# A change to a kernel

A Trainium2 kernel in raw Bass. Each change is traced through the code before it is run; then its result is given, and at the end why.

## The inputs

From the reference program:

~~~python
kernel_name = 'mk_macaron_d1_jaxref_r8_615368'
_drawn_inputs = setup_inputs
def setup_inputs(seed: int=0):
    np.random.seed(seed)
    _w = jnp.asarray
    def _L0_attn_setup():
        import jax, jax.numpy as jnp
        import numpy as np
        EPS = 1e-05
        NUM_HEADS = 16
        FEATURE_DIM = 16
        CHUNK = 64
        def _phi(x):
            f = x.shape[-1]
            return (x[..., :, None] * x[..., None, :]).reshape(*x.shape[:-1], f * f)
        key = jax.random.key(seed)
        ks = jax.random.split(key, 5)
        b, l, d = (4, 256, 128)
        h, f = (NUM_HEADS, FEATURE_DIM)
        hd = d // h
        scale = 0.02
        return {'hidden_states': jax.random.normal(ks[0], (b, l, d), jnp.float32), 'Wq': jax.random.normal(ks[1], (d, h * f), jnp.float32) * scale, 'Wk': jax.random.normal(ks[2], (d, h * f), jnp.float32) * scale, 'Wv': jax.random.normal(ks[3], (d, h * hd), jnp.float32) * scale, 'Wo': jax.random.normal(ks[4], (h * hd, d), jnp.float32) * scale}
    _L0_attn_in = _L0_attn_setup()
    def _L0_ffn_setup():
        import jax, jax.numpy as jnp
        import numpy as np
        K = 2
        CAP_FACTOR = 1.25
        key = jax.random.key(seed)
        ks = jax.random.split(key, 6)
        B, T, C, H, E = (8, 256, 128, 512, 8)
        return {'x': jax.random.normal(ks[0], (B, T, C), dtype=jnp.float32), 'Wr': jax.random.normal(ks[1], (C, E), dtype=jnp.float32) * 0.02, 'W1': jax.random.normal(ks[2], (E, C, H), dtype=jnp.float32) * 0.02, 'b1': jax.random.normal(ks[3], (E, H), dtype=jnp.float32) * 0.02, 'W2': jax.random.normal(ks[4], (E, H, C), dtype=jnp.float32) * 0.02, 'b2': jax.random.normal(ks[5], (E, C), dtype=jnp.float32) * 0.02}
    _L0_ffn_in = _L0_ffn_setup()
    _d = {'L0_attn_hidden_states': _L0_attn_in['hidden_states'], 'L0_attn_Wq': _L0_attn_in['Wq'], 'L0_attn_Wk': _L0_attn_in['Wk'], 'L0_attn_Wv': _L0_attn_in['Wv'], 'L0_attn_Wo': _L0_attn_in['Wo'], 'L0_ffn_Wr': _L0_ffn_in['Wr'], 'L0_ffn_W1': _L0_ffn_in['W1'], 'L0_ffn_b1': _L0_ffn_in['b1'], 'L0_ffn_W2': _L0_ffn_in['W2'], 'L0_ffn_b2': _L0_ffn_in['b2']}
    _x0 = _d['L0_attn_hidden_states']
    _d['L0_attn_hidden_states'] = jax.random.normal(jax.random.fold_in(jax.random.key(seed), 1), (8, 256, 128), dtype=_x0.dtype)
    del _x0
    return _d
def setup_inputs(seed=0):
    import zlib
    import numpy as np
    out = dict(_drawn_inputs(seed))
    spreads = {}
    factors = {'L0_attn_Wq': 6.404,
     'L0_attn_Wk': 6.228,
     'L0_attn_Wv': 4.762,
     'L0_attn_Wo': 4.704,
     'L0_ffn_Wr': 4.659,
     'L0_ffn_W1': 5.232,
     'L0_ffn_b1': 8.0,
     'L0_ffn_W2': 4.298,
     'L0_ffn_b2': 8.0}
    for name, (base, spread) in spreads.items():
        noise = np.random.default_rng([zlib.crc32(name.encode()), seed]).standard_normal(out[name].shape)
        drawn = base * np.exp(spread * noise) if base else spread * noise
        out[name] = jnp.asarray(drawn.astype(out[name].dtype))
    for name, factor in factors.items():
        out[name] = (out[name] * factor).astype(out[name].dtype)
    return out
~~~

## The kernel

This version passes the check below. Parts that the changes do not touch are left out, as marked.

~~~python
import concourse.bass as bass
from concourse import mybir
from contextlib import ExitStack
P = 128
B, T, C = 8, 256, 128
E, HID, K_TOP = 8, 512, 2
CAP = int(T / E * 1.25)
HEADS, F, HD = 16, 16, C // 16
TT = T // P
NT = B * TT
GB = 4
NG = B // GB
GT = GB * TT
SLOTS = E * CAP
KT = 3
SP_ = KT * P
GS = GB * CAP
HC = HID // P
NP = B // 2
PT = 2 * T
PTT = 2 * TT
LN_RING = 4
VW = 32
W1_RING = 7
LN_EPS = 1e-5
DEN_EPS = 1e-5
BIG = 1e30
HEAD_ORDER = [0, 2, 4, 6, 1, 3, 5, 7, 8, 10, 12, 14, 9, 11, 13, 15]
A_RING = 6
MISC = ("bt", "xt", "lg", "ps", "ot", "pw", "dph", "dpl", "yt", "cb", "qk", "v", "ox", "oT", "wo")
def weave(main, *sides):
    behind = [[] for _ in main]
    for start, every, stages in sides:
        for j, stage in enumerate(stages):
            behind[min(int(start + j * every), len(main) - 1)].append(stage)
    out = []
    for entry, extra in zip(main, behind):
        out += entry + extra
    return out
def stage_order():
    def norm(which, pair):
        return [("ln1", which, pair), ("ln2", which, pair)]
    def choose(l, g):
        return [("lg", l, g), ("c1", l, g), ("c2", l, g), ("sm", l, g), ("ps", l, g)]
    def spread(l, g):
        return [("ot", l, g, i) for i in range(GB)] + [("pw", l, g)]
    def dispatch(l, g):
        return [(kind, l, g, i) for i in range(GB) for kind in ("dph", "dpl")]
    def combine(l, g):
        yt, cb = ([(kind, l, g, i) for i in range(GB)] for kind in ("yt", "cb"))
        return [yt[0], yt[1], yt[2], cb[0], yt[3], cb[1], cb[2], cb[3]]
    def heads(p):
        return [("qk", p, w, c) for w in range(2) for c in range(2)]
    def experts(l, g):
        main = [[("up", l, g, 0)]]
        for e in range(E):
            if e + 1 < E:
                main.append([("up", l, g, e + 1)])
            main.append([("down", l, g, e)])
        return main
    order = [("bt",)]
    order += [("ln1", 0, 0), ("ln1", 0, 1), ("ln2", 0, 0), ("xt", 0, 0), ("ln2", 0, 1), ("xt", 0, 1)]
    order += choose(0, 0) + spread(0, 0) + [("ln1", 0, 2), ("ln1", 0, 3)] + dispatch(0, 0)
    order += weave(experts(0, 0), (0, 1, [("ln2", 0, 2), ("ln2", 0, 3)]), (2, 1, [("xt", 0, 2), ("xt", 0, 3)]),
                   (4, 1, choose(0, 1)), (10, .7, spread(0, 1)), (13, .4, dispatch(0, 1)))
    order += weave(experts(0, 1), (0, .8, combine(0, 0)), (6, 1, norm(1, 0)), (7, 1, [("xt", 1, 0)]), (8, 1, heads(0)),
                   (8, 1, norm(1, 1)), (12, 1, [("ld", 0), ("v", 0), ("v", 1), ("xt", 1, 1)]))
    main = []
    for n in range(B * HEADS // 2):
        main.append([("sc",) + divmod(n, HEADS // 2)])
        if n >= 3 and n % 2:
            b, q = divmod((n - 3) // 2, HEADS // 4)
            main[-1] += [("av", b, q)] + ([("xe", b, q // 2)] if q % 2 else [])
    sides = [(0, 1, [("ld", 1)]), (0, 1, heads(1)), (4, 1, [("v", 2), ("v", 3)]), (0, 1, combine(0, 1)),
             (6, 1, norm(1, 2)), (9, 1, [("xt", 1, 2)]), (10, 2, heads(2)), (10, 1, norm(1, 3)),
             (20, 1, [("xt", 1, 3)]), (22, 2, heads(3))]
    for b in range(B):
        if b >= 2:
            sides.append((8 * (b - 1) - 1, 1, [("ld", b)]))
        if b >= 4:
            sides.append((8 * (b - 3) + 2, 1, [("v", b)]))
        if b < B - 1:
            sides.append((8 * (b + 1) + 3, 2, [("ox", b), ("oT", b), ("wo", b)]))
    sides += [(25, 1, norm(2, 0)), (28, 1, [("xt", 2, 0)]), (40, 1, norm(2, 1)), (43, 1, [("xt", 2, 1)]),
              (44, 1, choose(1, 0)), (49, 1, spread(1, 0)), (55, 1, dispatch(1, 0)), (56, 1, norm(2, 2))]
    order += weave(main, *sides)
    order += [("av", B - 1, HEADS // 4 - 1), ("xe", B - 1, 1)]
    order += weave(experts(1, 0), (0, 1, [("ox", B - 1), ("oT", B - 1), ("wo", B - 1)]), (1, 1, [("xt", 2, 2)]),
                   (2, 1, norm(2, 3)), (5, 1, [("xt", 2, 3)]), (6, 1, choose(1, 1)), (11, .5, spread(1, 1)),
                   (13, .4, dispatch(1, 1)))
    order += weave(experts(1, 1), (0, .8, combine(1, 0)))
    order += combine(1, 1)
    return order
def macaron_program(nc, x_in, wq_in, wk_in, wv_in, wo_in, wr_in, w1_in, b1_in, w2_in, b2_in, out):
    f32, f16, i32 = mybir.dt.float32, mybir.dt.float16, mybir.dt.int32
    ALU, ACT, AX = mybir.AluOpType, mybir.ActivationFunctionType, mybir.AxisListType
    ORDER = stage_order()
    nth, seen, count_of = {}, {}, {}
    item = {}
    for s in ORDER:
        nth[s] = seen.get(s[0], 0)
# ... lines 102 to 105 left out
    def before(stage, kind):
        return count_of[stage].get(kind, 0)
    ctx = ExitStack()
    with ctx:
        def sb(name, shape, dt=f32):
            return ctx.enter_context(nc.sbuf_tensor(name, shape, dt))
        def sem(name):
            return ctx.enter_context(nc.semaphore(name))
# ... lines 114 to 123 left out
        lg = sb("lg", [P, GT, E])
# ... lines 125 to 136 left out
        oh = sb("oh", [P, GT, SP_], f16)
# ... lines 138 to 140 left out
        xe = sb("xe", [P, 2, 2, E, GS], f16)
# ... lines 142 to 149 left out
        wsm = sb("wsm", [P, 2, 8 + 3 * 256 - 128], f16)
        wo = sb("wo", [P, C])
        qk16 = sb("qk16", [P, 2, 2, 2, PT], f16)
        stack = sb("stack", [P, 2, 2, HEADS, T], f16)
        amat = sb("amat", [P, A_RING, 2, T + P])
        wsml = amat[:, 0, :, :].rearrange("p h c -> p (h c)")[:, 0:648]
# ... lines 156 to 166 left out
        ones16 = sb("ones16", [P, P], f16)
# ... lines 168 to 172 left out
        psS = ctx.enter_context(nc.psum_tensor("psS", [P, 4, 512], f32))
        psY = ctx.enter_context(nc.psum_tensor("psY", [P, 2, 512], f32))
        psM = ctx.enter_context(nc.psum_tensor("psM", [P, 2, 512], f32))
        scr = nc.dram_tensor("qk_parts", [NP, 2, 2, HEADS * F, PT], f16, kind="Internal").ap()
        x_loaded = [sem(f"x_loaded{c}") for c in range(4)]
        wr_loaded, wqkv_loaded = sem("wr_loaded"), sem("wqkv_loaded")
        bias_loaded = sem("bias_loaded")
        w1_loaded = [sem(f"w1_loaded{c}") for c in range(E)]
        w2_loaded = [sem(f"w2_loaded{c}") for c in range(E)]
        wo_loaded = sem("wo_loaded")
        eps_made, consts_made = sem("eps_made"), sem("consts_made")
        zeros_made = sem("zeros_made")
        wsm_hi, wsm_split = sem("wsm_hi"), sem("wsm_split")
        w1_hi, w1_split = sem("w1_hi"), sem("w1_split")
        bank_ready = [sem(f"bank_ready{c}") for c in range(2)]
        bank_taken = [sem(f"bank_taken{c}") for c in range(2)]
        var_ready, std_ready, x_split = sem("var_ready"), sem("std_ready"), sem("x_split")
        diff_ready, exp_ready = sem("diff_ready"), sem("exp_ready")
        sel_ready, prob_split, oh_ready = sem("sel_ready"), sem("prob_split"), sem("oh_ready")
        h_ready, h_taken = sem("h_ready"), sem("h_taken")
# ... lines 193 to 196 left out
        stack_loaded = [sem(f"stack_loaded{c}") for c in range(2)]
# ... lines 198 to 201 left out
        def wait_ready(eng, stage):
            k = item[stage]
            eng.wait_ge(bank_ready[k % 2], k // 2 + 1)
        def wait_taken(eng, stage):
            k = item[stage]
            eng.wait_ge(bank_taken[k % 2], k // 2 + 1)
        def bank(stage):
            return psM[:, item[stage] % 2, :]
        def bank16(stage):
            return bank(stage).bitcast(f16)
        def taken(stage):
            return bank_taken[item[stage] % 2]
        def token_parts(which, p):
            if which == 1:
                return xa[:, :, :, :], xTa[:, :, :, :]
            q = slice(PTT * (p % 2), PTT * (p % 2 + 1))
            return xf[:, p // 2, :, q, :], xTf[:, :, q, :]
        def parity(l, g):
            return (l * NG + g) % 2
        WR, WQ, WV = slice(0, 8), (8, 264), 520
        block = ctx.enter_context(nc.Block())
        @block.sync
        def _(sp):
            for c in range(4):
                sp.dma_start(x[:, 4 * c:4 * c + 4, :],
                             x_in[2 * c:2 * c + 2].rearrange("b (t p) c -> p (b t) c", p=P)).then_inc(x_loaded[c], 16)
                if c == 0:
                    sp.dma_start(wsml[:, WR], wr_in).then_inc(wr_loaded, 16)
                    sp.dma_start(bias_rows[0:E * HC, :], b1_in.rearrange("e (h c) -> (e h) c", c=P)).then_inc(bias_loaded, 16)
                    sp.dma_start(bias_rows[E * HC:, :], b2_in).then_inc(bias_loaded, 16)
            sp.dma_start(wsml[:, 8:264], wq_in).then_inc(wqkv_loaded, 16)
            sp.dma_start(wsml[:, 264:520], wk_in).then_inc(wqkv_loaded, 16)
            sp.dma_start(wsml[:, 520:648], wv_in).then_inc(wqkv_loaded, 16)
            sp.dma_start(wo[:, :], wo_in).then_inc(wo_loaded, 16)
            for e in range(E):
                if e >= W1_RING:
                    sp.wait_ge(w1_split, e - W1_RING + 1)
                sp.dma_start(w1s[:, e % W1_RING, :], w1_in[e]).then_inc(w1_loaded[e], 16)
                sp.dma_start(w2[:, e, :, :], w2_in[e].rearrange("(h p) c -> p h c", p=P)).then_inc(w2_loaded[e], 16)
            n_stored = 0
            for s in ORDER:
                if s[0] == "qk":
                    _, p, w, c = s
                    wait_taken(sp, s)
                    sp.dma_start(scr[p, w, :, c * P:(c + 1) * P, :].rearrange("a r t -> r a t"),
                                 qk16[:, w, c, :, :]).then_inc(qk_stored[2 * w + c], 16)
                elif s[0] == "ld":
                    b = s[1]
                    p = b // 2
                    for c in range(4):
                        sp.wait_ge(qk_stored[c], 16 * (p + 1))
                    if b >= 2:
                        sp.wait_ge(s_ready, (b - 1) * HEADS // 2)
                    for w in range(2):
                        for r in range(4):
                            part = (r % 2) if w == 0 else (r // 2)
                            src = scr[p, w, part, :, (b % 2) * T:(b % 2 + 1) * T].rearrange("(h f) t -> f h t", f=F)
                            sp.dma_start(stack[r * F:(r + 1) * F, b % 2, w, :, :], src).then_inc(stack_loaded[b % 2], 16)
                elif s[0] == "cb" and s[1] == 1:
                    _, _, g, i = s
                    wait_taken(sp, s)
                    b = g * GB + i
                    sp.dma_start(out[b].rearrange("(t p) c -> p t c", p=P),
                                 x[:, TT * b:TT * b + TT, :]).then_inc(stored, 16)
                    n_stored += 1
            sp.wait_ge(stored, 16 * n_stored)
        @block.gpsimd
        def _(pool):
            steps = [0]
            def link(ins):
                steps[0] += 1
                ins.then_inc(pool_step, 1)
                pool.wait_ge(pool_step, steps[0])
            pool.memset(eps[:, :], LN_EPS).then_inc(eps_made, 1)
            pool.memset(ident16[:, :], 0.0)
            pool.memset(ones16[:, :], 1.0)
            pool.iota(iota_i[:, :], pattern=[[1, CAP]], base=1, channel_multiplier=0)
            pool.iota(rank_i[:, :, :], pattern=[[0, GT], [-1, E]], base=E, channel_multiplier=0)
            link(pool.memset(ident[:, :], 0.0))
            pool.affine_select(out=ident16[:, :], in_=ident16[:, :], pattern=[[-1, P]], compare_op=ALU.not_equal,
                               fill=1.0, base=0, channel_multiplier=1)
            pool.affine_select(out=ident[:, :], in_=ident[:, :], pattern=[[-1, P]], compare_op=ALU.not_equal,
                               fill=1.0, base=0, channel_multiplier=1)
            pool.affine_select(out=upper16[:, :], in_=ones16[:, :], pattern=[[1, P]], compare_op=ALU.is_gt,
                               fill=0.0, base=0, channel_multiplier=-1)
            pool.tensor_copy(iota[:, :], iota_i[:, :])
            pool.tensor_copy(rank[:, :, :], rank_i[:, :, :]).then_inc(consts_made, 1)
            pool.memset(oh[:, :, SLOTS:], 0.0)
            pm = pmask[:, :].rearrange("p (b k a e) -> p b k a e", b=GB, k=KT, a=2)
            link(pool.memset(pmask[:, :], 1.0))
            link(pool.affine_select(out=pm, in_=pm, pattern=[[0, GB], [P, KT], [0, 2], [-CAP, E]],
                                    compare_op=ALU.is_ge, fill=0.0, base=0, channel_multiplier=1))
            last = pool.affine_select(out=pm, in_=pm, pattern=[[0, GB], [-P, KT], [0, 2], [CAP, E]],
                                      compare_op=ALU.is_gt, fill=0.0, base=CAP, channel_multiplier=-1)
            last.then_inc(consts_made, 1)
            def split_small(n, cols):
                pool.wait_ge(wsm_hi, n)
                pool.tensor_tensor(wsm[:, 1, cols], wsml[:, cols], wsm[:, 0, cols], ALU.subtract).then_inc(wsm_split, 1)
            split_small(1, WR)
            for e in range(E):
                pool.wait_ge(w1_hi, e + 1)
                pool.tensor_tensor(w1[:, 1, e, :], w1s[:, e % W1_RING, :], w1[:, 0, e, :], ALU.subtract).then_inc(w1_split, 1)
            pool.memset(yT[:, :, :, SLOTS:], 0.0).then_inc(zeros_made, 1)
            split_small(2, slice(8, 648))
            pool.wait_ge(wsm_split, 2)
            link(pool.memset(stack[4 * F:, :, :, :, :], 0.0))
            link(pool.memset(vst[:, :, :, :, :], 0.0))
            pool.memset(vst[:, :, :, :, 2 * HD:2 * HD + 1], 1.0)
            pool.memset(vst[:, :, :, :, VW + 2 * HD + 1:VW + 2 * HD + 2], 1.0).then_inc(zeros_made, 1)
            for s in ORDER:
                if s[0] == "sc":
                    n = nth[s]
                    pool.wait_ge(s_taken, n + 1)
                    d = amat[:, n % A_RING, :, 0:2 * P].rearrange("p h (c t) -> p h c t", t=P)
                    pool.affine_select(out=d, in_=d, pattern=[[0, 2], [0, 2], [1, P]], compare_op=ALU.is_ge,
                                       fill=0.0, base=0, channel_multiplier=-1).then_inc(a_ready, 1)
        @block.scalar
        def _(act):
            act.wait_ge(eps_made, 1)
            act.activation(warm[:, :], eps[:, :], ACT.Sqrt)
            act.wait_ge(wr_loaded, 16)
            act.activation(wsm[:, 0, WR], wsml[:, WR], ACT.Copy).then_inc(wsm_hi, 1)
            def split_w1(e):
                act.wait_ge(w1_loaded[e], 16)
                act.activation(w1[:, 0, e, :], w1s[:, e % W1_RING, :], ACT.Copy).then_inc(w1_hi, 1)
            n_w1 = 0
            for s in ORDER:
                kind = s[0]
                n = nth[s]
                if kind == "ln1":
                    act.wait_ge(var_ready, n + 1)
                    act.activation(std[:, n % LN_RING, :], meanvar[:, n % LN_RING, :, 1], ACT.Sqrt,
                                   bias=eps[:, :]).then_inc(std_ready, 1)
                elif kind == "c1":
                    act.wait_ge(diff_ready, n + 1)
                    act.activation(lexp[:, :, :], ldiff[:, :, :], ACT.Exp).then_inc(exp_ready, 1)
                elif kind == "up":
                    _, l, g, e = s
                    if n >= 2:
                        act.wait_ge(y_ready, n - 1)
                    if n == 0:
                        wait_taken(act, ("bt",))
                    for c in range(HC):
                        if c % 2 == 0:
                            act.wait_ge(h_ready, 2 * n + c // 2 + 1)
                        ins = act.activation(hid[:, n % 2, c, :], psS[:, 2 * (n % 2) + c // 2, (c % 2) * GS:(c % 2 + 1) * GS],
                                             ACT.Relu, bias=biasT[:, e * HC + c:e * HC + c + 1])
                    ins.then_inc(h_taken, 1)
                elif kind == "down":
                    _, l, g, e = s
                    if n == 0:
                        act.wait_ge(zeros_made, 1)
                    act.wait_ge(y_ready, n + 1)
                    act.activation(yT[:, parity(l, g), :, e * CAP:(e + 1) * CAP],
                                   psY[:, n % 2, 0:GS].rearrange("p (b c) -> p b c", b=GB), ACT.Identity,
                                   bias=biasT[:, E * HC + e:E * HC + e + 1]).then_inc(y_taken, 1)
                elif kind == "yt":
                    i = s[3]
                    wait_taken(act, s)
                    act.activation(y16[:, 0, i, :], yp[:, n % 2, :], ACT.Copy).then_inc(yh_ready, 1)
                elif kind == "qk":
                    _, p, w, c = s
                    wait_ready(act, s)
                    if p:
                        act.wait_ge(qk_stored[2 * w + c], 16 * p)
                    act.activation(qk16[:, w, c, 0, :], bank(s), ACT.Copy, scale=F ** -0.5 if w == 0 else 1.0)\
                        .then_inc(qk_hi, 1)
                elif kind == "sc":
                    act.wait_ge(s_ready, n + 1)
                    if n >= A_RING:
                        act.wait_ge(av_done, (n - A_RING) // 2 + 1)
                    act.activation(amat[:, n % A_RING, :, :], psS[:, 2 * (n % 2):2 * (n % 2) + 2, 0:T + P], ACT.Square)\
                        .then_inc(s_taken, 1)
                elif kind == "oT":
                    wait_ready(act, s)
                    act.activation(oT[:, :], bank(s)[:, 0:T], ACT.Copy).then_inc(taken(s), 1)
                if s in (("ln1", 0, 1), ("c1", 0, 0), ("c2", 0, 0), ("sm", 0, 0), ("dph", 0, 0, 0)):
                    for _ in range(1 if s[0] == "ln1" else 2 if s[0] in ("c1", "c2") else 1):
                        split_w1(n_w1)
                        n_w1 += 1
                elif s == ("dph", 0, 0, 2):
                    split_w1(n_w1)
                    n_w1 += 1
                    act.wait_ge(wqkv_loaded, 48)
                    act.activation(wsm[:, 0, 8:648], wsml[:, 8:648], ACT.Copy).then_inc(wsm_hi, 1)
            assert n_w1 == E
        @block.vector
        def _(dve):
            steps = [0]
            def link(ins):
                steps[0] += 1
                ins.then_inc(dve_step, 1)
                dve.wait_ge(dve_step, steps[0])
            def over_experts(t):
                return t[:, :].unsqueeze(2).broadcast_to([P, GT, E])
            dve.wait_ge(consts_made, 1)
            for s in ORDER:
                kind = s[0]
                n = nth[s]
                if kind == "bt":
                    wait_ready(dve, s)
                    dve.tensor_copy(biasT[:, :], bank(s)[:, 0:E * HC + E]).then_inc(taken(s), 1)
                elif kind == "ln1":
                    _, which, p = s
                    if which == 0:
                        dve.wait_ge(x_loaded[p], 16)
                    else:
                        for b in (2 * p, 2 * p + 1):
                            wait_taken(dve, ("cb", 0, b // GB, b % GB) if which == 1 else ("wo", b))
                    for i in range(PTT):
                        ins = dve.bn_stats(stats[:, n % LN_RING, i, :], x[:, PTT * p + i, :])
# ... lines 413 to 461 left out
                elif kind == "sm":
# ... lines 463 to 467 left out
                    link(dve.tensor_copy(p16[:, :, 0, :], prob[:, :, :]))
                    dve.tensor_tensor(p16[:, :, 1, :], prob[:, :, :], p16[:, :, 0, :], ALU.subtract).then_inc(prob_split, 1)
                elif kind == "ps":
                    wait_ready(dve, s)
                    dve.scalar_tensor_tensor(out=key[:, :, :, :].rearrange("p a b e -> p (a b e)"),
                                             in0=bank(s)[:, 0:GT * E], scalar=1.0,
                                             in1=sel[:, :, :, :].rearrange("p a b e -> p (a b e)"),
                                             op0=ALU.add, op1=ALU.mult).then_inc(taken(s), 1)
                    wait_taken(dve, s)
                    for i in range(GB):
                        dve.tensor_tensor(
                            oh[:, TT * i:TT * i + TT, 0:SLOTS].rearrange("p a (e c) -> p a e c", e=E),
                            iota[:, :].unsqueeze(1).unsqueeze(1).broadcast_to([P, TT, E, CAP]),
                            key[:, :, i, :].unsqueeze(3).broadcast_to([P, TT, E, CAP]),
                            ALU.is_equal).then_inc(oh_ready, 1)
                elif kind == "pw":
                    _, l, g = s
                    if n == 0:
                        dve.wait_ge(consts_made, 2)
                    wait_ready(dve, s)
                    pm = yp[:, 0, 0:GB * KT * 2 * E]
                    if before(s, "yt"):
                        dve.wait_ge(yl_ready, before(s, "yt"))
                    dve.tensor_tensor(pm, bank(s)[:, 0:GB * KT * 2 * E], pmask[:, :], ALU.mult).then_inc(taken(s), 1)
                    wait_taken(dve, s)
                    link(dve.tensor_reduce(pslot[:, parity(l, g), :], pm.rearrange("p (s a) -> p s a", a=2 * E), AX.X, ALU.add))
                elif kind == "ot":
                    _, l, g, i = s
                    wait_ready(dve, s)
                    dve.tensor_copy(ohT[:, parity(l, g), i, :, :].rearrange("p k t -> p (k t)"),
                                    bank16(s)[:, 0:KT * T]).then_inc(taken(s), 1)
                elif kind in ("dph", "dpl"):
                    _, l, g, i = s
                    wait_ready(dve, s)
                    dve.tensor_copy(xe[:, parity(l, g), int(kind == "dpl"), :, i * CAP:(i + 1) * CAP],
                                    bank(s)[:, 0:SLOTS].rearrange("p (e c) -> p e c", e=E)).then_inc(taken(s), 1)
                elif kind == "yt":
                    _, l, g, i = s
                    wait_ready(dve, s)
                    if n >= 2:
                        dve.wait_ge(yl_ready, n - 1)
                    u = parity(l, g)
                    dve.tensor_tensor(yp[:, n % 2, :].rearrange("p (k c) -> p k c", k=KT),
                                      bank(s)[:, 0:SP_].rearrange("p (k c) -> p k c", k=KT),
                                      pslot[:, u, KT * i:KT * i + KT].unsqueeze(2).broadcast_to([P, KT, C]),
                                      ALU.mult).then_inc(taken(s), 1)
                    dve.wait_ge(yh_ready, n + 1)
                    dve.tensor_tensor(y16[:, 1, i, :], yp[:, n % 2, :], y16[:, 0, i, :], ALU.subtract).then_inc(yl_ready, 1)
                elif kind == "cb":
                    _, l, g, i = s
                    t = g * GT + TT * i
                    wait_ready(dve, s)
                    xt = x[:, t:t + TT, :].rearrange("p t c -> p (t c)")
                    dve.tensor_tensor(xt, bank(s)[:, 0:T], xt, ALU.add).then_inc(taken(s), 1)
                elif kind == "qk":
                    _, p, w, c = s
                    dve.wait_ge(qk_hi, n + 1)
                    dve.scalar_tensor_tensor(out=qk16[:, w, c, 1, :], in0=bank(s), scalar=F ** -0.5 if w == 0 else 1.0,
                                             in1=qk16[:, w, c, 0, :], op0=ALU.mult, op1=ALU.subtract).then_inc(taken(s), 1)
                elif kind == "v":
                    b = s[1]
# ... lines 529 to 532 left out
                    for a in range(2):
                        c0 = a * (VW + HD)
                        ins = dve.tensor_copy(vst[:, b % 4, :, :, c0:c0 + HD], v[:, :, :, a, :])
                    ins.then_inc(taken(s), 1)
                elif kind == "xe":
                    _, b, half = s
                    dve.wait_ge(av_done, 4 * b + 2 * half + 2)
                    dve.tensor_copy(xy[:, b % 2, half, :], psY[:, half, 0:T]).then_inc(xy_taken, 1)
                elif kind == "ox":
# ... lines 542 to 545 left out
                    dve.tensor_tensor(onorm[:, :, :].rearrange("p t (g a d) -> p (t g) a d", a=2, d=HD),
                                      r[:, :, 0:2 * HD].rearrange("p g (a d) -> p g a d", a=2),
                                      rden[:, :, :].unsqueeze(3).broadcast_to([P, 16, 2, HD]), ALU.mult).then_inc(taken(s), 1)
                elif kind == "wo":
                    b = s[1]
                    wait_ready(dve, s)
                    xt = x[:, TT * b:TT * b + TT, :].rearrange("p t c -> p (t c)")
                    dve.tensor_tensor(xt, bank(s)[:, 0:T], xt, ALU.add).then_inc(taken(s), 1)
        @block.tensor
        def _(pe):
            mm = pe.matmul
            def take_bank(stage):
                k = item[stage]
                if k >= 2:
                    pe.wait_ge(bank_taken[k % 2], k // 2)
            def three(dst, lhs, rhs):
                mm(dst, lhs(0), rhs(0), start=True, stop=False)
                mm(dst, lhs(0), rhs(1), start=False, stop=False)
                return mm(dst, lhs(1), rhs(0), start=False, stop=True)
            pe.wait_ge(consts_made, 1)
            for s in ORDER:
                kind = s[0]
                n = nth[s]
                if kind in MISC:
                    take_bank(s)
                    m = bank(s)
                last = None
                if kind == "bt":
                    pe.wait_ge(bias_loaded, 32)
                    nb = E * HC + E
                    last = pe.transpose(m[:, 0:nb], bias_rows[:, :], ident[0:nb, 0:nb])
                elif kind == "xt":
                    pe.wait_ge(x_split, nth[("ln2",) + s[1:]] + 1)
                    src = token_parts(*s[1:])[0]
                    m16 = bank16(s)
# ... lines 581 to 584 left out
                elif kind == "lg":
                    _, l, g = s
                    wait_taken(pe, ("xt", 2 * l, 2 * g))
                    wait_taken(pe, ("xt", 2 * l, 2 * g + 1))
                    if n == 0:
                        pe.wait_ge(wsm_split, 1)
                    for t in range(GT):
                        for a in range(2):
                            last = mm(m[:, t * 2 * E:(t + 1) * 2 * E], xTf[:, a, t, :], wsm[:, :, WR],
                                      start=(a == 0), stop=(a == 1))
                elif kind == "ps":
                    pe.wait_ge(sel_ready, n + 1)
                    w = GB * E
                    mm(m[:, 0:w], upper16[:, :], sel[:, 0, :, :], start=True, stop=True)
                    mm(m[:, w:2 * w], ones16[:, :], sel[:, 0, :, :], start=True, stop=False)
                    last = mm(m[:, w:2 * w], upper16[:, :], sel[:, 1, :, :], start=False, stop=True)
                elif kind == "ot":
                    i = s[3]
                    pe.wait_ge(oh_ready, n + 1)
                    m16 = bank16(s)
                    for k in range(KT):
                        for t in range(TT):
                            o = (k * TT + t) * P
                            last = pe.transpose(m16[:, o:o + P], oh[:, TT * i + t, k * P:(k + 1) * P], ident16[:, :])
                elif kind == "pw":
                    pe.wait_ge(prob_split, n + 1)
                    for i in range(GB):
                        for k in range(KT):
                            o = (i * KT + k) * 2 * E
                            for t in range(TT):
                                last = mm(m[:, o:o + 2 * E], oh[:, TT * i + t, k * P:(k + 1) * P],
                                          p16[:, TT * i + t, :, :], start=(t == 0), stop=(t == TT - 1))
                elif kind in ("dph", "dpl"):
                    i = s[3]
                    for t in range(TT):
                        last = mm(m[:, 0:SLOTS], xf[:, parity(*s[1:3]), int(kind == "dpl"), TT * i + t, :], oh[:, TT * i + t, 0:SLOTS],
                                  start=(t == 0), stop=(t == TT - 1))
                elif kind == "up":
                    _, l, g, e = s
                    u = parity(l, g)
                    if e == 0:
                        for i in range(GB):
                            wait_taken(pe, ("dph", l, g, i))
                            wait_taken(pe, ("dpl", l, g, i))
                    if n < E:
                        pe.wait_ge(w1_split, e + 1)
# ... lines 631 to 639 left out
                elif kind == "down":
# ... lines 641 to 646 left out
                    if before(s, "xe"):
                        pe.wait_ge(xy_taken, before(s, "xe"))
                    for c in range(HC):
                        ins = mm(psY[:, n % 2, 0:GS], w2[:, e, c, :], hid[:, n % 2, c, :], start=(c == 0), stop=(c == HC - 1))
                    ins.then_inc(y_ready, 1)
                elif kind == "yt":
                    _, l, g, i = s
                    pe.wait_ge(y_taken, nth[("down", l, g, E - 1)] + 1)
                    for k in range(KT):
                        last = pe.transpose(m[:, k * P:(k + 1) * P], yT[:, parity(l, g), i, k * P:(k + 1) * P], ident[:, :])
                elif kind == "cb":
                    _, l, g, i = s
                    pe.wait_ge(yl_ready, nth[("yt", l, g, i)] + 1)
                    for t in range(TT):
                        for k in range(KT):
# ... lines 662 to 664 left out
                elif kind == "qk":
                    _, p, w, c = s
                    wait_taken(pe, ("xt", 1, p))
                    if n == 0:
                        pe.wait_ge(wsm_split, 2)
                    o = WQ[w] + c * P
                    last = three(m, lambda a: wsm[:, a, o:o + P],
                                 lambda a: xTa[:, a, :, :].rearrange("p t c -> p (t c)"))
                elif kind == "v":
                    for t in range(TT):
                        last = three(m[:, t * P:(t + 1) * P], lambda a: xTa[:, a, TT * (s[1] % 2) + t, :], lambda a: wsm[:, a, WV:WV + C])
                elif kind == "sc":
                    _, b, pair = s
                    if pair == 0:
                        pe.wait_ge(stack_loaded[b % 2], 8 * 16 * (b // 2 + 1))
                        if b == 0:
                            pe.wait_ge(zeros_made, 2)
                    if n >= 2:
                        pe.wait_ge(s_taken, n - 1)
                    else:
                        pe.wait_ge(h_taken, before(s, "up"))
                    for j in range(2):
                        h = HEAD_ORDER[2 * pair + j]
                        d = psS[:, 2 * (n % 2) + j, :]
# ... lines 689 to 733 left out
INPUTS = ["L0_attn_hidden_states", "L0_attn_Wq", "L0_attn_Wk", "L0_attn_Wv", "L0_attn_Wo",
          "L0_ffn_Wr", "L0_ffn_W1", "L0_ffn_b1", "L0_ffn_W2", "L0_ffn_b2"]
def kernel(**inputs):
# ... lines 737 to 741 left out
    for name in INPUTS:
        a = np.ascontiguousarray(inputs[name])
        arrays[f"in_{name}"] = a
        args.append(nc.dram_tensor(f"in_{name}", a.shape, mybir.dt.from_np(a.dtype), kind="ExternalInput").ap())
    args.append(nc.dram_tensor("out", (B, T, C), mybir.dt.float32, kind="ExternalOutput").ap())
# ... lines 747 to 749 left out
~~~

## The check

Each version is built for the chip and then run in the instruction-level simulator with its race detector on. The run must end, and the outputs must be finite and agree with the reference within bounds. A version can fail by a data race, a semaphore race, a deadlock, NaN or inf, wrong values, a read of memory that it has not written, or a refusal by the build. The simulator fills memory that was never written with NaN and refuses most reads of bytes that still belong to an earlier tile. The race detector takes semaphore waits and drains, with what follows from them, as order. Queue order serves between TensorE's matmuls and transposes, except in the row-tile case below; on another engine it does not order a compute instruction's write after an earlier compute instruction's read, whatever the distance. It also counts as data races, when nothing orders them, two engines on one PSUM bank and 32-partition quadrant, reads included; two matmuls from different row tiles of one tiling mode into one bank and quadrant; and two Pool instructions in which different Q7 cores both read or both write the same 16 partitions, the cores being counted from each operand's start partition. A wait on an engine's compute instruction covers its earlier compute instructions. Most reads of SBUF or PSUM bytes last written under another tensor's name are refused, padding included.

## Change 1, to the kernel above

~~~diff
--- before.py
+++ after.py
@@ -22,6 +22,7 @@
 LN_RING = 4
 VW = 32
 W1_RING = 7
+WARM_UP = 64
 LN_EPS = 1e-5
 DEN_EPS = 1e-5
 BIG = 1e30
@@ -41,9 +42,9 @@
     def norm(which, pair):
         return [("ln1", which, pair), ("ln2", which, pair)]
     def choose(l, g):
-        return [("lg", l, g), ("c1", l, g), ("c2", l, g), ("sm", l, g), ("ps", l, g)]
+        return [("lg", l, g), ("c1", l, g), ("c2", l, g), ("ps", l, g)]
     def spread(l, g):
-        return [("ot", l, g, i) for i in range(GB)] + [("pw", l, g)]
+        return [("sm", l, g), ("pw", l, g)] + [("ot", l, g, i) for i in range(GB)]
     def dispatch(l, g):
         return [(kind, l, g, i) for i in range(GB) for kind in ("dph", "dpl")]
     def combine(l, g):
@@ -58,13 +59,12 @@
                 main.append([("up", l, g, e + 1)])
             main.append([("down", l, g, e)])
         return main
-    order = [("bt",)]
-    order += [("ln1", 0, 0), ("ln1", 0, 1), ("ln2", 0, 0), ("xt", 0, 0), ("ln2", 0, 1), ("xt", 0, 1)]
-    order += choose(0, 0) + spread(0, 0) + [("ln1", 0, 2), ("ln1", 0, 3)] + dispatch(0, 0)
-    order += weave(experts(0, 0), (0, 1, [("ln2", 0, 2), ("ln2", 0, 3)]), (2, 1, [("xt", 0, 2), ("xt", 0, 3)]),
-                   (4, 1, choose(0, 1)), (10, .7, spread(0, 1)), (13, .4, dispatch(0, 1)))
-    order += weave(experts(0, 1), (0, .8, combine(0, 0)), (6, 1, norm(1, 0)), (7, 1, [("xt", 1, 0)]), (8, 1, heads(0)),
-                   (8, 1, norm(1, 1)), (12, 1, [("ld", 0), ("v", 0), ("v", 1), ("xt", 1, 1)]))
+    order = [("bt",), ("ln1", 0, 0), ("ln1", 0, 1), ("ln2", 0, 0), ("xt", 0, 0), ("ln2", 0, 1), ("xt", 0, 1)]
+    order += choose(0, 0) + dispatch(0, 0)
+    order += weave(experts(0, 0), (0, .5, spread(0, 0)), (2, 1, norm(0, 2)), (4, 1, norm(0, 3)),
+                   (4, 2, [("xt", 0, 2), ("xt", 0, 3)]), (7, 1, choose(0, 1)), (11.5, .5, dispatch(0, 1)))
+    order += weave(experts(0, 1), (0, .5, spread(0, 1)), (1, .8, combine(0, 0)), (6, 1, norm(1, 0)), (9, 1, [("xt", 1, 0)]),
+                   (10, 1, heads(0)), (10, 1, norm(1, 1)), (14, 1, [("ld", 0), ("v", 0), ("v", 1), ("xt", 1, 1)]))
     main = []
     for n in range(B * HEADS // 2):
         main.append([("sc",) + divmod(n, HEADS // 2)])
@@ -82,13 +82,13 @@
         if b < B - 1:
             sides.append((8 * (b + 1) + 3, 2, [("ox", b), ("oT", b), ("wo", b)]))
     sides += [(25, 1, norm(2, 0)), (28, 1, [("xt", 2, 0)]), (40, 1, norm(2, 1)), (43, 1, [("xt", 2, 1)]),
-              (44, 1, choose(1, 0)), (49, 1, spread(1, 0)), (55, 1, dispatch(1, 0)), (56, 1, norm(2, 2))]
+              (44, 1, choose(1, 0)), (49, 1, dispatch(1, 0)), (57, 1, spread(1, 0)), (57, 1, norm(2, 2))]
     order += weave(main, *sides)
     order += [("av", B - 1, HEADS // 4 - 1), ("xe", B - 1, 1)]
     order += weave(experts(1, 0), (0, 1, [("ox", B - 1), ("oT", B - 1), ("wo", B - 1)]), (1, 1, [("xt", 2, 2)]),
-                   (2, 1, norm(2, 3)), (5, 1, [("xt", 2, 3)]), (6, 1, choose(1, 1)), (11, .5, spread(1, 1)),
-                   (13, .4, dispatch(1, 1)))
-    order += weave(experts(1, 1), (0, .8, combine(1, 0)))
+                   (2, 1, norm(2, 3)), (5, 1, [("xt", 2, 3)]), (7, 1, choose(1, 1)),
+                   (11.5, .5, dispatch(1, 1)))
+    order += weave(experts(1, 1), (0, .5, spread(1, 1)), (2, .8, combine(1, 0)))
     order += combine(1, 1)
     return order
 def macaron_program(nc, x_in, wq_in, wk_in, wv_in, wo_in, wr_in, w1_in, b1_in, w2_in, b2_in, out):
@@ -180,7 +180,7 @@
         w1_loaded = [sem(f"w1_loaded{c}") for c in range(E)]
         w2_loaded = [sem(f"w2_loaded{c}") for c in range(E)]
         wo_loaded = sem("wo_loaded")
-        eps_made, consts_made = sem("eps_made"), sem("consts_made")
+        eps_made, ones_made, consts_made = sem("eps_made"), sem("ones_made"), sem("consts_made")
         zeros_made = sem("zeros_made")
         wsm_hi, wsm_split = sem("wsm_hi"), sem("wsm_split")
         w1_hi, w1_split = sem("w1_hi"), sem("w1_split")
@@ -252,11 +252,9 @@
                         sp.wait_ge(qk_stored[c], 16 * (p + 1))
                     if b >= 2:
                         sp.wait_ge(s_ready, (b - 1) * HEADS // 2)
-                    for w in range(2):
-                        for r in range(4):
-                            part = (r % 2) if w == 0 else (r // 2)
-                            src = scr[p, w, part, :, (b % 2) * T:(b % 2 + 1) * T].rearrange("(h f) t -> f h t", f=F)
-                            sp.dma_start(stack[r * F:(r + 1) * F, b % 2, w, :, :], src).then_inc(stack_loaded[b % 2], 16)
+                    for w, r, part, np_ in ((0, 0, 0, 2), (0, 2, 0, 2), (1, 0, 0, 2), (1, 2, 1, 1), (1, 3, 0, 1)):
+                        src = scr[p, w, part:part + np_, :, (b % 2) * T:(b % 2 + 1) * T].rearrange("a (f h) t -> (a f) h t", f=F)
+                        sp.dma_start(stack[r * F:(r + np_) * F, b % 2, w, :, :], src).then_inc(stack_loaded[b % 2], 16)
                 elif s[0] == "cb" and s[1] == 1:
                     _, _, g, i = s
                     wait_taken(sp, s)
@@ -274,7 +272,7 @@
                 pool.wait_ge(pool_step, steps[0])
             pool.memset(eps[:, :], LN_EPS).then_inc(eps_made, 1)
             pool.memset(ident16[:, :], 0.0)
-            pool.memset(ones16[:, :], 1.0)
+            pool.memset(ones16[:, :], 1.0).then_inc(ones_made, 1)
             pool.iota(iota_i[:, :], pattern=[[1, CAP]], base=1, channel_multiplier=0)
             pool.iota(rank_i[:, :, :], pattern=[[0, GT], [-1, E]], base=E, channel_multiplier=0)
             link(pool.memset(ident[:, :], 0.0))
@@ -294,15 +292,19 @@
             last = pool.affine_select(out=pm, in_=pm, pattern=[[0, GB], [-P, KT], [0, 2], [CAP, E]],
                                       compare_op=ALU.is_gt, fill=0.0, base=CAP, channel_multiplier=-1)
             last.then_inc(consts_made, 1)
-            def split_small(n, cols):
-                pool.wait_ge(wsm_hi, n)
-                pool.tensor_tensor(wsm[:, 1, cols], wsml[:, cols], wsm[:, 0, cols], ALU.subtract).then_inc(wsm_split, 1)
-            split_small(1, WR)
+            pool.wait_ge(wsm_hi, 1)
+            pool.tensor_tensor(wsm[:, 1, WR], wsml[:, WR], wsm[:, 0, WR], ALU.subtract).then_inc(wsm_split, 1)
             for e in range(E):
                 pool.wait_ge(w1_hi, e + 1)
                 pool.tensor_tensor(w1[:, 1, e, :], w1s[:, e % W1_RING, :], w1[:, 0, e, :], ALU.subtract).then_inc(w1_split, 1)
             pool.memset(yT[:, :, :, SLOTS:], 0.0).then_inc(zeros_made, 1)
-            split_small(2, slice(8, 648))
+            pool.wait_ge(wsm_hi, 2)
+            for w in range(2):
+                o = WQ[w]
+                pool.tensor_tensor(wsm[:, 1, o:o + 256].rearrange("p (f h) -> p f h", h=HEADS),
+                                   wsml[:, o:o + 256].rearrange("p (h f) -> p f h", f=F),
+                                   wsm[:, 0, o:o + 256].rearrange("p (f h) -> p f h", h=HEADS), ALU.subtract)
+            pool.tensor_tensor(wsm[:, 1, WV:], wsml[:, WV:], wsm[:, 0, WV:], ALU.subtract).then_inc(wsm_split, 1)
             pool.wait_ge(wsm_split, 2)
             link(pool.memset(stack[4 * F:, :, :, :, :], 0.0))
             link(pool.memset(vst[:, :, :, :, :], 0.0))
@@ -335,6 +337,11 @@
                 elif kind == "c1":
                     act.wait_ge(diff_ready, n + 1)
                     act.activation(lexp[:, :, :], ldiff[:, :, :], ACT.Exp).then_inc(exp_ready, 1)
+                elif kind == "dph" and n < GB:
+                    _, l, g, i = s
+                    wait_ready(act, s)
+                    act.activation(xe[:, parity(l, g), 0, :, i * CAP:(i + 1) * CAP],
+                                   bank(s)[:, 0:SLOTS].rearrange("p (e c) -> p e c", e=E), ACT.Copy).then_inc(taken(s), 1)
                 elif kind == "up":
                     _, l, g, e = s
                     if n >= 2:
@@ -375,15 +382,19 @@
                 elif kind == "oT":
                     wait_ready(act, s)
                     act.activation(oT[:, :], bank(s)[:, 0:T], ACT.Copy).then_inc(taken(s), 1)
-                if s in (("ln1", 0, 1), ("c1", 0, 0), ("c2", 0, 0), ("sm", 0, 0), ("dph", 0, 0, 0)):
-                    for _ in range(1 if s[0] == "ln1" else 2 if s[0] in ("c1", "c2") else 1):
-                        split_w1(n_w1)
-                        n_w1 += 1
-                elif s == ("dph", 0, 0, 2):
+                for _ in range({("ln1", 0, 1): 1, ("c1", 0, 0): 2, ("ps", 0, 0): 3, ("dph", 0, 0, 0): 1}.get(s, 0)):
                     split_w1(n_w1)
                     n_w1 += 1
+                if s == ("dph", 0, 0, 3):
+                    split_w1(n_w1)
+                    n_w1 += 1
+                elif s == ("up", 0, 0, 0):
                     act.wait_ge(wqkv_loaded, 48)
-                    act.activation(wsm[:, 0, 8:648], wsml[:, 8:648], ACT.Copy).then_inc(wsm_hi, 1)
+                    for w in range(2):
+                        o = WQ[w]
+                        act.activation(wsm[:, 0, o:o + 256].rearrange("p (f h) -> p f h", h=HEADS),
+                                       wsml[:, o:o + 256].rearrange("p (h f) -> p f h", f=F), ACT.Copy)
+                    act.activation(wsm[:, 0, WV:], wsml[:, WV:], ACT.Copy).then_inc(wsm_hi, 1)
             assert n_w1 == E
         @block.vector
         def _(dve):
@@ -496,7 +507,7 @@
                     wait_ready(dve, s)
                     dve.tensor_copy(ohT[:, parity(l, g), i, :, :].rearrange("p k t -> p (k t)"),
                                     bank16(s)[:, 0:KT * T]).then_inc(taken(s), 1)
-                elif kind in ("dph", "dpl"):
+                elif kind in ("dph", "dpl") and not (kind == "dph" and n < GB):
                     _, l, g, i = s
                     wait_ready(dve, s)
                     dve.tensor_copy(xe[:, parity(l, g), int(kind == "dpl"), :, i * CAP:(i + 1) * CAP],
@@ -562,6 +573,9 @@
                 mm(dst, lhs(0), rhs(0), start=True, stop=False)
                 mm(dst, lhs(0), rhs(1), start=False, stop=False)
                 return mm(dst, lhs(1), rhs(0), start=False, stop=True)
+            pe.wait_ge(ones_made, 1)
+            for _ in range(WARM_UP):
+                mm(psS[:, 0, 0:P], ones16[:, :], ones16[:, :], start=True, stop=True)
             pe.wait_ge(consts_made, 1)
             for s in ORDER:
                 kind = s[0]
@@ -676,7 +690,7 @@
                 elif kind == "sc":
                     _, b, pair = s
                     if pair == 0:
-                        pe.wait_ge(stack_loaded[b % 2], 8 * 16 * (b // 2 + 1))
+                        pe.wait_ge(stack_loaded[b % 2], 5 * 16 * (b // 2 + 1))
                         if b == 0:
                             pe.wait_ge(zeros_made, 2)
                     if n >= 2:
~~~

### Trace

1. The diff, hunk by hunk.
 - `WARM_UP = 64` is a new constant.
 - `choose` becomes lg, c1, c2, ps. `spread` becomes sm, pw, four ot.
 - The order now runs `choose(0, 0) + dispatch(0, 0)`, with `spread(0, 0)` woven into the first expert pass. Groups (0,1), (1,0) and (1,1) follow the same form. Touched through it: `oh`, `p16`, `yp`, `pslot`, `ohT` and the two psM banks.
 - A semaphore `ones_made` is added.
 - The `stack` loads go from eight to five per batch, with an (f h) row order of `scr`.
 - Pool: `ones_made` increment; permuted lows of Wq and Wk in `wsm`.
 - ACT: takes the first four dph banks into `xe`; the w1 split positions move; permuted highs.
 - DVE: skips those dph stages.
 - PE: 64 warm-up matmuls into `psS[:, 0, 0:P]`; the `stack_loaded` threshold becomes 5*16.

2. Warm-up. PE waits `ones_made` 1, incremented by the memset that writes all of `ones16`. The moving and stationary operands are f16 [128,128], and the output is 512 bytes of bank 0 of psS. No other engine touches psS until the first up, whose h_ready comes later on the PE queue. The Trainium skill's PSUM page says a matmul with the first flag clears the bits of its bank, and no group is open there. Closed.

3. Stack loads. Old w=0 parts for r=0..3 were 0,1,0,1 and w=1 parts were 0,0,1,1. New w=0 is 0,1 then 0,1. New w=1 is 0,1 at r=0,1, then 1 at r=2 and 0 at r=3. The products are hi·hi, lo·lo, hi·lo, lo·hi: the same four terms in another order. The (a f) merge has a stride of 256*512 elements, equal to 16 steps of f at 16*512, so it forms one dimension. Five DMAs of 16 give 80, and the wait is 80*(b//2+1): 80 for b=0, 320 for b=6. Counts agree.

4. Permutation. ACT writes column o+16f+h from `wsml` column o+16h+f, over 256 columns at o=8 and o=264. Pool subtracts in the same order. V runs from 520 to 648, 128 columns. Only the last ACT copy increments `wsm_hi`, and a wait on it covers the two earlier ones. `wsm_split` 2 likewise covers Pool's three. `scr` row 16f+h is then read as "(f h)", and c halves f into 0..7 and 8..15. Values hold.

5. w1 splits. ln1 gives 1, c1 gives 2, ps gives 3, dph 0 gives 1, dph 3 gives 1: total 8, as the assert demands. Split 7 needs `w1_loaded[7]`, which needs `w1_split` 1, and Pool reaches that from `w1_hi` 1 and the first `wsm_split`. No cycle is seen.

6. ACT takes dph for n=0..3 with `wait_ready`, then increments `taken(s)`. Could two engines increment one bank's semaphore unordered? Item k waits in `take_bank` for `bank_taken[k % 2] >= k // 2`, so item k+2 is filled only after item k's taker. Increments per bank are serial. ACT writes SBUF f16 from f32 PSUM, which is legal. dph and dpl write different halves of `xe`, and up waits both kinds. Closed.

7. Reordered oh. The writers are DVE's four `tensor_tensor(oh[...0:SLOTS]...).then_inc(oh_ready, 1)` in ps, columns 0 to 319. Pool writes only columns 320 to 383. PE's readers are ot, pw and dph/dpl. Only ot holds `pe.wait_ge(oh_ready, n + 1)`. In the old order ot 0..3 and pw preceded dispatch on PE, so four waits had passed before any dph. In the new order, lg, ps, dph 0, dpl 0 are consecutive MISC items. Does anything else order dph after the oh writes?

8. Items by number. bt is 0, xt(0,0) is 1, xt(0,1) is 2, lg is 3, ps is 4, dph 0 is 5, dpl 0 is 6, dph 1 is 7. For dph 0, `take_bank` waits `bank_taken[1] >= 2`: items 1 and 3 taken, meaning lg. For dpl 0 it waits `bank_taken[0] >= 3`, reached by ps's increment. That increment sits on the `scalar_tensor_tensor` that writes `key`, ahead of all four oh instructions. So even dpl 0 has no order after the oh writes. The dph branch itself goes straight to `mm(..., xf[...], oh[:, TT * i + t, 0:SLOTS], ...)`, and the printed branch has no wait. dph 1 waits dph 0's taker, now ACT, which says nothing about DVE. The x operand is ordered, since xt waited `x_split`.

9. Timing of the first trip. PE issues ps after `sel_ready` 1, then dph 0 with its bank already free. DVE cannot start `key` before ps's matmuls finish, then needs `wait_taken`, then writes oh for i=0. PE's read of oh rows 0 and 1 therefore comes ahead of DVE's write, with no semaphore edge either way. The bytes at columns 0..319 have no writer before it, so NaN is also fed in. Group (0,1) has the same gap: its ps rewrites oh and its dispatch starts after ps with no `oh_ready` wait.

10. pw waits `prob_split`, incremented by DVE's sm, which now follows ps in DVE order, so pw's reads of oh are covered. ot keeps its wait. DVE's rewrite of oh at ps(0,1) follows `wait_ready` on later PE items, which covers the old readers. Only dph/dpl are exposed.

11. Closing sm. `lexp` and the c2 results stay in place until c1 of the next group, at slot 7, while sm runs at slot 0. The internals of sm are left out in part, but its order among DVE instructions relative to c2 is kept. `yp` in pw(0,1) precedes yt(0,0), at slot 0 against slot 1, and the linked reduce ends before yt writes.

12. Weighing. One fault is certain by the printed lines: PE's dph/dpl reads of `oh` are unordered with DVE's writes, on every group and every schedule. Its symptoms could also be reported as an unwritten read or NaN, since the first read precedes the write. With the race detector on, the pair of unordered accesses in SBUF is the underlying and likeliest report. The forecast is a data race on `oh`, with the unwritten read as the next candidate.

Verdict before the run: it fails with a data race (chance of passing: 3 in 100).

### Result

The version read memory that it had not written, or went out of bounds.

~~~text
RuntimeError: Attempt to read data for sbuf tensor oh (id: 29) accessed memory that's uninitialized
~~~

## Trying a fix

Steps 7 to 9 found this fault: sbuf tensor `oh` (id: 29) in the message is what the unguarded `dph`/`dpl` matmuls read. The repair must supply `oh_ready` order to both kinds in every group; their shared PE branch does so once.

~~~diff
--- before.py
+++ after.py
@@ -631,4 +631,5 @@
                 elif kind in ("dph", "dpl"):
                     i = s[3]
+                    pe.wait_ge(oh_ready, n + 1)
                     for t in range(TT):
                         last = mm(m[:, 0:SLOTS], xf[:, parity(*s[1:3]), int(kind == "dpl"), TT * i + t, :], oh[:, TT * i + t, 0:SLOTS],
~~~

Each kind occurs `GB` times per group, in the order of DVE's `oh_ready` increments, so `n + 1` counts exactly the write for that group and `i`. DVE reaches those writes once `ps` is done, needing no later PE stage, so no cycle arises. The remaining risk is a fault hidden behind the first stop, in the left-out parts of `sm` or in the permuted stack loads; neither shows in the printed lines. Chance of passing: 88 in 100.

The patched version passed the check.

The run confirms the cure: the message is gone and the check passes; nothing was run on a chip. No part of the change is undone; dispatch loses only its freedom to start before its group's `oh` is written. The wait adds no order under `dpl`, where `dph` of the same group and `i` has already waited for that count, and the later `ot` wait is redundant too.

## Why change 1 failed

The rule comes from the check: most reads of unwritten bytes are refused, this matmul's among them. Before the change the four `ot` waits stood ahead of `dispatch` on the TensorE queue and covered it.

A chip would be harmed too (not run): the Trainium skill's architecture page says engines synchronize only through semaphores, so the matmul would take whatever `oh` held.

The trace in hindsight. Steps 7 to 9 found the missing wait, and step 9 had the read "ahead of DVE's write". Step 12 went wrong: "the unwritten read as the next candidate". It assumed that the race report would come first. Step 9's own order, with the check's refusal of unwritten reads, pointed to an unwritten read as the first report; even its "NaN is also fed in" should have been a refusal.

Step 12's "PE's dph/dpl reads of `oh` are unordered with DVE's writes" is too broad. In the first group `dpl` 1 is item 8 and waits for `bank_taken[0]` at 4, `dpl` 0's drain, which DVE issues after all four `oh` writes. By the check's rule that covers it and what follows, so only `dph` 0, `dpl` 0 and `dph` 1 are exposed. For group (0,1) the missing wait threatens stale data, since `oh` is already written.

Step 10 also skipped Pool's padding columns, which `pw` and `ot` read. They are covered: the first `lg` waits for `wsm_split` 1, which Pool increments after that memset. Step 11 puts `c1` of the next group at slot 7; slot 7 holds `lg`, and `c1` is at slot 8, which does not change its conclusion.

To carry over. When stages are reordered, list for each moved consumer the waits that stages formerly ahead of it on its queue supplied, and check them on the first trip, and on later trips, where a missing wait can let the read take stale data. If the bytes that a matmul reads have no earlier writer and it can start at once, forecast the unwritten read before the race.
